# A change to a kernel

A Trainium2 kernel in Tile for eight cores. Each change is traced through the code before it is run; then its result is given, and at the end why.

## The inputs

From the reference program:

~~~python
kernel_name = 'mk_xattn_ffn_d1_seqx_r8_6848a2'
~~~

The reference program's inputs, by name, type and shape, before any split over the cores:

~~~text
x: bfloat16 [4, 256, 256]
ctx_1024: bfloat16 [4, 256, 128]
L0_xattn_in_proj_w: bfloat16 [256, 128]
L0_xattn_conv_w: bfloat16 [256, 4]
L0_xattn_conv_b: bfloat16 [256]
L0_xattn_x_proj_w: bfloat16 [40, 256]
L0_xattn_dt_proj_w: bfloat16 [256, 8]
L0_xattn_dt_proj_b: bfloat16 [256]
L0_xattn_A_log: bfloat16 [256, 16]
L0_xattn_D: bfloat16 [256]
L0_ffn_w_gate: bfloat16 [256, 8]
L0_ffn_w1: bfloat16 [8, 256, 512]
L0_ffn_w3: bfloat16 [8, 256, 512]
L0_ffn_w2: bfloat16 [8, 512, 256]
~~~

## The kernel

This version passes the check below.

~~~python
from contextlib import ExitStack
import concourse.bass as bass
import concourse.tile as tile
from concourse import mybir
from concourse.replica_groups import get_cc_xor_peer_info
F32 = mybir.dt.float32
BF16 = mybir.dt.bfloat16
ACT = mybir.ActivationFunctionType
ALU = mybir.AluOpType
GROUPS = [list(range(8))]
def input_shard_spec():
    ab = ("core_a", "core_b")
    return {
        "x": (ab, "hbm", None),
        "ctx_1024": (ab, None, None),
        "L0_xattn_dt_proj_w": ("hbm", None),
        "L0_xattn_dt_proj_b": ("hbm",),
        "L0_xattn_A_log": ("hbm", None),
        "L0_xattn_D": ("hbm",),
    }
BDVE = (0, 1)
WARM = (1, 1, 1, 2, 2, 2, 2, 0)
def kernel(tc: tile.TileContext, ins: dict, outs: list) -> None:
    nc = tc.nc
    eng = mybir.EngineType
    with (
        tc.sbuf_pool(name="const", bufs=1) as cp,
        tc.sbuf_pool(name="work", bufs=4) as wp,
        tc.manual_schedule(engines={eng.PE, eng.Activation, eng.DVE, eng.Pool, eng.SP}),
    ):
        with ExitStack() as ctx:
            _body(ctx, tc, nc, ins, outs[0], cp, wp)
def _body(ctx, tc, nc, ins, out, cp, wp):
    ctx_sb = cp.tile([128, 2, 128], BF16, name="ctx_sb")
    win_sb = cp.tile([128, 2, 128], BF16, name="win_sb")
    cw_sb = cp.tile([128, 2, 4], BF16, name="cw_sb")
    cb_sb = cp.tile([128, 2], BF16, name="cb_sb")
    xpw_sb = cp.tile([40, 256], BF16, name="xpw_sb")
    dtw_sb = cp.tile([128, 8], BF16, name="dtw_sb")
    dtb_sb = cp.tile([128, 1], BF16, name="dtb_sb")
    alog_sb = cp.tile([128, 16], BF16, name="alog_sb")
    d_sb = cp.tile([128, 1], BF16, name="d_sb")
    x_sb = cp.tile([128, 256], BF16, name="x_sb")
    wg_sb = cp.tile([128, 2, 8], BF16, name="wg_sb")
    w1_sb = cp.tile([128, 8, 2, 512], BF16, name="w1_sb")
    w3_sb = cp.tile([128, 8, 2, 512], BF16, name="w3_sb")
    w2_sb = cp.tile([128, 8, 4, 256], BF16, name="w2_sb")
    nc.sync.dma_start(out=cw_sb[:], in_=ins["L0_xattn_conv_w"].rearrange("(c p) k -> p c k", p=128))
    nc.sync.dma_start(out=win_sb[:], in_=ins["L0_xattn_in_proj_w"].rearrange("(c p) d -> p c d", p=128))
    nc.sync.dma_start(out=ctx_sb[:], in_=ins["ctx_1024"][0].rearrange("(c p) d -> p c d", p=128))
    nc.sync.dma_start(out=xpw_sb[:], in_=ins["L0_xattn_x_proj_w"][:])
    nc.sync.dma_start(out=dtw_sb[:], in_=ins["L0_xattn_dt_proj_w"][:])
    nc.sync.dma_start(out=x_sb[:], in_=ins["x"][0])
    nc.sync.dma_start(out=cb_sb[:], in_=ins["L0_xattn_conv_b"].rearrange("(c p) -> p c", p=128))
    ident = cp.tile([128, 128], BF16, name="ident")
    nc.gpsimd.memset(ident[:], 0.0)
    nc.gpsimd.affine_select(out=ident[:], in_=ident[:], compare_op=ALU.not_equal, fill=1.0, base=0,
                            pattern=[[-1, 128]], channel_multiplier=1)
    nident = cp.tile([128, 128], BF16, name="nident")
    nc.gpsimd.memset(nident[:], 0.0)
    nc.gpsimd.affine_select(out=nident[:], in_=nident[:], compare_op=ALU.not_equal, fill=-1.0, base=0,
                            pattern=[[-1, 128]], channel_multiplier=1)
    nc.sync.dma_start(out=alog_sb[:], in_=ins["L0_xattn_A_log"][:])
    nc.sync.dma_start(out=dtb_sb[:], in_=ins["L0_xattn_dt_proj_b"].rearrange("(p o) -> p o", o=1))
    nc.sync.dma_start(out=d_sb[:], in_=ins["L0_xattn_D"].rearrange("(p o) -> p o", o=1))
    nc.sync.dma_start(out=wg_sb[:], in_=ins["L0_ffn_w_gate"].rearrange("(k p) e -> p k e", p=128))
    for e in range(8):
        nc.sync.dma_start(out=w1_sb[:, e], in_=ins["L0_ffn_w1"][e].rearrange("(k p) i -> p k i", p=128))
        nc.sync.dma_start(out=w3_sb[:, e], in_=ins["L0_ffn_w3"][e].rearrange("(k p) i -> p k i", p=128))
        nc.sync.dma_start(out=w2_sb[:, e], in_=ins["L0_ffn_w2"][e].rearrange("(k p) i -> p k i", p=128))
    slide = cp.tile([128, 248], BF16, name="slide")
    zz = cp.tile([128, 240], BF16, name="zz")
    nc.vector.memset(zz[:], 0.0)
    nc.vector.memset(slide[:], 0.0)
    mhalf = cp.tile([128, 1], F32, name="mhalf")
    nc.vector.memset(mhalf[:], -0.5)
    eps = cp.tile([128, 1], F32, name="eps")
    nc.vector.memset(eps[:], 1e-5)
    hT = cp.tile([128, 260], BF16, name="hT")
    nc.vector.memset(hT[:, 0:4], 0.0)
    dA_bufs = []
    for i in range(4):
        t = cp.tile([128, 2, 256], F32, name=f"dA{i}")
        nc.vector.memset(t[:, :, 0:1], 0.0)
        dA_bufs.append(t)
    gsel = cp.tile([128, 16], BF16, name="gsel")
    e8m = cp.tile([128, 8], BF16, name="e8m")
    cwf = cp.tile([128, 2, 4], F32, name="cwf")
    recv_x = cp.tile([128, 128], BF16, name="recv_x")
    recv_o = [cp.tile([128, n, 256], BF16, name=f"recv_o{i}") for i, n in enumerate((3, 4))]
    for t in recv_o:
        nc.vector.memset(t[:], 0.0)
    scr = cp.tile([128, 1], F32, name="scr")
    nc.scalar.activation(scr[:], mhalf[:], ACT.Silu)
    sel = cp.tile([128, 16, 16, 8], BF16, name="sel")
    nc.gpsimd.tensor_copy(sel[:], nident[:].rearrange("p (g k) -> p g k", k=8).unsqueeze(2).to_broadcast([128, 16, 16, 8]))
    st0 = cp.tile([128, 6], F32, name="st0")
    mv0 = cp.tile([128, 2], F32, name="mv0")
    rs0 = cp.tile([128, 1], F32, name="rs0")
    ve0 = cp.tile([128, 1], F32, name="ve0")
    nb0 = cp.tile([128, 1], F32, name="nb0")
    sz = cp.tile([128, 256], BF16, name="sz")
    wk = cp.tile([128, 2, 4, 128], BF16, name="wk")
    dg = cp.tile([128, 2, 4, 128], BF16, name="dg")
    u = cp.tile([128, 2, 256], BF16, name="u")
    uo = cp.tile([128, 256], BF16, name="uo")
    xpT = cp.tile([128, 2, 40], BF16, name="xpT")
    dtT = cp.tile([8, 128], BF16, name="dtT")
    m_sb = cp.tile([128, 2, 128], BF16, name="m_sb")
    bw = cp.tile([128, 2, 2, 128], BF16, name="bw")
    am = cp.tile([128, 16, 8], BF16, name="am")
    arep = cp.tile([128, 16], F32, name="arep")
    dd = cp.tile([128, 128], BF16, name="dd")
    dd2 = cp.tile([128, 2, 256], BF16, name="dd2")
    bc = cp.tile([128, 2, 256], BF16, name="bc")
    pt = ctx.enter_context(tc.psum_pool(name="pt", bufs=2))
    def small(shape, dtype, name):
        return pt.tile(shape, dtype, name=name, tag="small")
    with tc.psum_pool(name="pro", bufs=1) as pp:
        ht_ps = pp.tile([128, 512], BF16, name="ht_ps")
        wk0_ps = [pp.tile([128, 256], F32, name=f"wk0_ps{i}") for i in range(2)]
        wk1_ps = pp.tile([128, 512], F32, name="wk1_ps")
        xc_ps = [pp.tile([128, 256], F32, name=f"xc_ps{c}") for c in range(2)]
        hT_ps, tp_ps = ht_ps[:, 0:256], ht_ps[:, 256:512]
        warm_ps = small([128, 512], F32, "warm_ps")
        def warm(n, cols):
            for _ in range(n):
                nc.tensor.matmul(warm_ps[:, 0:cols], lhsT=zz[:, 0:128], rhs=zz[:, 0:cols], start=True, stop=True)
        warm(11, 240)
        warm(3, 64)
        mv_ps = small([128, 2, 256], F32, "mv_ps")
        v_ps = mv_ps[:, 1, :]
        with nc.allow_low_precision(reason="0/1 selector"):
            nc.vector.tensor_reduce(out=slide[:, 120:128], in_=ident[:].rearrange("p (n k) -> p k n", k=8),
                                    axis=mybir.AxisListType.X, op=ALU.add)
            nc.vector.tensor_reduce(out=gsel[:], in_=ident[:].rearrange("p (g k) -> p g k", k=8),
                                    axis=mybir.AxisListType.X, op=ALU.add)
        nc.vector.tensor_copy(e8m[:], slide[:, 120:128])
        for c in range(2):
            nc.vector.tensor_tensor(out=dg[:, c], in0=ident[:].unsqueeze(1).to_broadcast([128, 4, 128]),
                                    in1=cw_sb[:, c, :].unsqueeze(2).to_broadcast([128, 4, 128]), op=ALU.mult)
        for i in range(2):
            nc.tensor.matmul(wk0_ps[i][:], lhsT=win_sb[:, 0, :], rhs=dg[:, 0, 2 * i:2 * i + 2].rearrange("p k e -> p (k e)"), start=True, stop=True)
        for c in range(2):
            nc.tensor.transpose(ht_ps[:, c * 128:(c + 1) * 128], ctx_sb[:, c, :], ident[:])
        nc.scalar.copy(wk[:, 0, 0:2].rearrange("p k e -> p (k e)"), wk0_ps[0][:])
        nc.vector.tensor_copy(wk[:, 0, 2:4].rearrange("p k e -> p (k e)"), wk0_ps[1][:])
        nc.scalar.copy(hT[:, 3:259], hT_ps)
        nc.tensor.matmul(wk1_ps[:], lhsT=win_sb[:, 1, :], rhs=dg[:, 1].rearrange("p k e -> p (k e)"), start=True, stop=True)
        nc.tensor.transpose(ht_ps[0:8, 384:512], dtw_sb[:], ident[:])
        nc.scalar.copy(dtT[:], ht_ps[0:8, 384:512])
        nc.vector.tensor_copy(wk[:, 1].rearrange("p k e -> p (k e)"), wk1_ps[:])
        nc.vector.bn_stats(out=st0[:], in_=x_sb[:])
        nc.vector.bn_aggr(out=mv0[:], in_=st0[:])
        nc.vector.tensor_scalar(out=ve0[:], in0=mv0[:, 1:2], scalar1=1e-5, scalar2=None, op0=ALU.add)
        nc.gpsimd.tensor_tensor(out=rs0[:], in0=ve0[:], in1=mhalf[:], op=ALU.pow)
        pid = nc.vector.partition_id()
        half = nc.vector.snap(pid % 2)
        other = nc.vector.snap(1 - half)
        for c in range(2):
            for k in range(4):
                nc.tensor.matmul(xc_ps[c][:], lhsT=wk[:, c, k, :], rhs=hT[:, k:k + 256], start=(k == 0), stop=(k == 3))
            nc.scalar.activation(u[:, c, :], xc_ps[c][:], ACT.Silu, bias=cb_sb[:, c:c + 1])
        for i in range(2):
            nc.tensor.matmul(mv_ps[:, 0, i * 128:(i + 1) * 128], lhsT=xpw_sb[0:8, i * 128:(i + 1) * 128], rhs=dtT[:], start=True, stop=True)
        nc.vector.tensor_copy(m_sb[:].rearrange("p c e -> p (c e)"), mv_ps[:, 0, :])
        for c in range(2):
            nc.tensor.transpose(ht_ps[:, 256 + c * 40:256 + (c + 1) * 40], xpw_sb[:, c * 128:(c + 1) * 128], ident[0:40, 0:40])
        nc.vector.tensor_copy(xpT[:].rearrange("p c k -> p (c k)"), tp_ps[:, 0:80])
        for c in range(2):
            nc.vector.tensor_scalar(out=bw[:, c, 0].rearrange("p (n k) -> p n k", k=8),
                                    in0=xpT[:, c, 8:24].unsqueeze(2).to_broadcast([128, 16, 8]), scalar1=-1.0, scalar2=None, op0=ALU.mult)
            nc.vector.tensor_copy(bw[:, c, 1].rearrange("p (n k) -> p n k", k=8),
                                  xpT[:, c, 24:40].unsqueeze(2).to_broadcast([128, 16, 8]))
        for c in range(2):
            nc.tensor.matmul(v_ps, lhsT=m_sb[:, c, :], rhs=u[:, c, :], start=(c == 0), stop=(c == 1))
        nc.vector.tensor_copy(uo[:], u[:, bass.ds(half, 1), :])
        nc.scalar.activation(dd2[:, 0, :], v_ps, ACT.Softplus, bias=dtb_sb[:])
        bc_ps = small([128, 2, 256], F32, "bc_ps")
        for t in range(2):
            for c in range(2):
                nc.tensor.matmul(bc_ps[:, t, :], lhsT=bw[:, c, t, :], rhs=u[:, c, :], start=(c == 0), stop=(c == 1))
        nc.vector.tensor_tensor(out=am[:], in0=alog_sb[:].unsqueeze(2).to_broadcast([128, 16, 8]),
                                in1=e8m[:].unsqueeze(1).to_broadcast([128, 16, 8]), op=ALU.mult)
        nc.vector.tensor_copy(bc[:], bc_ps[:])
        a_ps = small([128, 16], F32, "a_ps")
        nc.tensor.matmul(a_ps[:], lhsT=am[:].rearrange("p n k -> p (n k)"), rhs=gsel[:], start=True, stop=True)
        nc.vector.tensor_tensor(out=dd2[:, 1, :], in0=dd2[:, 0, :], in1=uo[:], op=ALU.mult)
        nc.scalar.activation(arep[:], a_ps[:], ACT.Exp)
    with tc.psum_pool(name="pbig", bufs=3) as pbig:
        y_ps = small([128, 256], F32, "y_ps")
        reps, cs_t, pend, done_y = {}, {}, [], 0
        def emit_rep(q):
            reps[q] = [pbig.tile([128, 2, 256], F32, name=f"rep{t}") for t in range(2)]
            for t in range(2):
                for i in range(2):
                    nc.tensor.matmul(reps[q][t][:, i, :], lhsT=sel[:, 2 * q + i].rearrange("p n k -> p (n k)"),
                                     rhs=dd2[:, t, :], start=True, stop=True)
        def emit_y(q):
            for i in range(2):
                g = 2 * q + i
                nc.tensor.matmul(y_ps[:], lhsT=slide[:, 120 - 8 * g:248 - 8 * g], rhs=cs_t[q][:, i, :],
                                 start=False, stop=(g == 15))
        def emit_cmul(q, e, gs=(0, 2)):
            if q not in cs_t:
                cs_t[q] = wp.tile([128, 2, 256], BF16, name="cs", bufs=8)
            n = gs[1] - gs[0]
            e.tensor_tensor(out=cs_t[q][:, gs[0]:gs[1], :], in0=s_ts[q][:, gs[0]:gs[1], :],
                            in1=bc[:, 1, :].unsqueeze(1).to_broadcast([128, n, 256]), op=ALU.mult)
        def warm(n, cols):
            for _ in range(n):
                nc.tensor.matmul(warm_ps[:, 0:cols], lhsT=ident[:], rhs=w1_sb[:, 0, 0, 0:cols], start=True, stop=True)
        emit_rep(0)
        emit_rep(1)
        emit_rep(2)
        du_t, b_ts, s_ts = {}, {}, {}
        def emit_du(q):
            du_t[q] = wp.tile([128, 2, 256], BF16, name="du")
            nc.scalar.copy(du_t[q][:], reps[q][1][:])
        def emit_dA(q):
            for i in range(2):
                g = 2 * q + i
                nc.scalar.activation(dA_bufs[q % 4][:, i, 1:256], reps[q][0][:, i, 1:256], ACT.Exp, scale=arep[:, g:g + 1])
        def emit_b(q):
            b_ts[q] = wp.tile([128, 2, 256], BF16, name="b_t")
            (nc.vector if q in BDVE else nc.gpsimd).tensor_tensor(
                out=b_ts[q][:], in0=reps[q][1][:] if q in BDVE else du_t[q][:], in1=bc[:, 0, :].unsqueeze(1).to_broadcast([128, 2, 256]), op=ALU.mult)
        def emit_scan(q):
            s_ts[q] = wp.tile([128, 2, 256], BF16, name="s", bufs=8)
            nc.vector.tensor_tensor_scan(out=s_ts[q][:].rearrange("p g l -> p (g l)"),
                                         data0=dA_bufs[q % 4][:].rearrange("p g l -> p (g l)"),
                                         data1=b_ts[q][:].rearrange("p g l -> p (g l)"), initial=0.0, op0=ALU.mult, op1=ALU.add)
        emit_b(0)
        emit_b(1)
        emit_dA(0)
        emit_dA(1)
        emit_du(2)
        emit_rep(3)
        emit_du(3)
        warm_ps = small([128, 512], F32, "warm_ps")
        pool_order = {0: (2, 3), 1: (4,), 2: (5,), 3: (6, "C1"), 4: (7, "C2"), 5: ("C3",)}
        dve_c = {1: (0,), 4: (4,), 5: (5,), 6: (6,), 7: (7,)}
        y_order = {2: (0,), 4: (1,), 5: (4,), 6: (2, 5), 7: (3,)}
        for q in range(8):
            if q == 1:
                nc.vector.tensor_tensor(out=dd[:], in0=ident[:], in1=d_sb[:].to_broadcast([128, 128]), op=ALU.mult)
                xp = cp.tile([128, 2, 128], BF16, name="xp")
                for i, h in ((0, half), (1, other)):
                    nc.vector.tensor_copy(xp[:, i, :], x_sb[:, bass.ds(h * 128, 128)])
                nc.vector.tensor_scalar(out=nb0[:], in0=mv0[:, 0:1], scalar1=rs0[:], scalar2=-1.0, op0=ALU.mult, op1=ALU.mult)
                nc.tensor.matmul(y_ps[:], lhsT=dd[:], rhs=uo[:], start=True, stop=False)
            emit_scan(q)
            for it in pool_order.get(q, ()):
                if isinstance(it, str):
                    emit_cmul(int(it[1]), nc.gpsimd, (0, 1) if it == "C3" else (0, 2))
                else:
                    if it not in du_t:
                        if it not in reps:
                            emit_rep(it)
                        emit_du(it)
                    emit_b(it)
            if q + 2 < 8:
                if q + 2 not in reps:
                    emit_rep(q + 2)
                emit_dA(q + 2)
            for p in dve_c.get(q, ()):
                emit_cmul(p, nc.vector)
            if q == 6:
                emit_cmul(3, nc.vector, (1, 2))
            if WARM[q]:
                warm(WARM[q], 512)
            for p in y_order.get(q, ()):
                emit_y(p)
        nc.scalar.activation(sz[:], x_sb[:], ACT.Silu, bias=nb0[:], scale=rs0[:])
        emit_y(6)
        emit_y(7)
    bk = ctx.enter_context(tc.psum_pool(name="bk", bufs=6))
    def bank(shape, name):
        return bk.tile(shape, F32, name=name, tag="bank")
    g_own = cp.tile([128, 128], BF16, name="g_own")
    g_oth = cp.tile([128, 128], BF16, name="g_oth")
    nc.vector.tensor_tensor(out=g_oth[:], in0=y_ps[:, bass.ds(other * 128, 128)], in1=sz[:, bass.ds(other * 128, 128)], op=ALU.mult)
    nc.vector.tensor_tensor(out=g_own[:], in0=y_ps[:, bass.ds(half * 128, 128)], in1=sz[:, bass.ds(half * 128, 128)], op=ALU.mult)
    res = [cp.tile([128, 128], BF16, name=f"res{i}") for i in range(2)]
    with tc.collective(replica_groups=GROUPS, shared_outs=[recv_x[:], recv_o[0][:], recv_o[1][:]], sems=3) as cc:
        sx, *so = cc.sems
        for arm in tc.SwitchCoreId([mybir.EngineType.Pool], n=128):
            peer = get_cc_xor_peer_info(arm.logical, 1)
            cc.remote_dma(recv_x[:], g_oth[:], remote_sem=sx, pid=peer.peer_pid, routing_id=peer.peer_routing_id, dma_engine_mask=peer.peer_dma_mask)
            cc.wait_inc(sx, bin(peer.peer_dma_mask).count("1"), acquire=[recv_x[:]])
        st1 = cp.tile([128, 2, 6], F32, name="st1")
        mv1 = cp.tile([128, 2], F32, name="mv1")
        rs1 = cp.tile([128, 1], F32, name="rs1")
        x2_ps = small([128, 2, 128], F32, "x2_ps")
        warm_ps = bank([128, 512], "warm_ps")
        def warm(n, cols):
            for _ in range(n):
                nc.tensor.matmul(warm_ps[:, 0:cols], lhsT=ident[:], rhs=w1_sb[:, 0, 0, 0:cols], start=True, stop=True)
        nc.tensor.matmul(x2_ps[:, 0, :], lhsT=ident[:], rhs=xp[:, 0, :], start=True, stop=False)
        nc.tensor.matmul(x2_ps[:, 0, :], lhsT=g_own[:], rhs=ident[:], start=False, stop=True)
        nc.vector.bn_stats(out=st1[:, 0, :], in_=x2_ps[:, 0, :])
        nc.tensor.matmul(x2_ps[:, 1, :], lhsT=ident[:], rhs=xp[:, 1, :], start=True, stop=False)
        warm(3, 128)
        nc.tensor.matmul(x2_ps[:, 1, :], lhsT=recv_x[:], rhs=ident[:], start=False, stop=True)
        nc.vector.bn_stats(out=st1[:, 1, :], in_=x2_ps[:, 1, :])
        nc.vector.bn_aggr(out=mv1[:], in_=st1[:])
        nc.scalar.activation(rs1[:], mv1[:, 1:2], ACT.Abs_reciprocal_sqrt, bias=eps[:])
        scr2 = cp.tile([128, 1], F32, name="scr2")
        nc.scalar.activation(scr2[:], mhalf[:], ACT.Silu)
        xn = cp.tile([128, 256], BF16, name="xn")
        nc.vector.tensor_scalar(out=xn[:], in0=x2_ps[:].rearrange("p i e -> p (i e)"), scalar1=mv1[:, 0:1], scalar2=rs1[:], op0=ALU.subtract, op1=ALU.mult)
        warm(12, 128)
        xt_ps = small([128, 2, 128], BF16, "xt_ps")
        xT = cp.tile([128, 2, 128], BF16, name="xT")
        for k in range(2):
            nc.tensor.transpose(xt_ps[:, k, :], xn[:, k * 128:(k + 1) * 128], ident[:])
        warm(4, 128)
        nc.vector.tensor_copy(xT[:, bass.ds(half, 1), :], xt_ps[:, 0, :].unsqueeze(1))
        nc.vector.tensor_copy(xT[:, bass.ds(other, 1), :], xt_ps[:, 1, :].unsqueeze(1))
        x2 = cp.tile([128, 256], F32, name="x2")
        for i, h in ((0, half), (1, other)):
            nc.vector.tensor_copy(x2[:, bass.ds(h * 128, 128)], x2_ps[:, i, :])
        a_t, b_t, hh_t = {}, {}, {}
        acc = [None, None]
        def up(e, js=(0, 1, 2, 3)):
            n = len(js) * 128
            a_t[e, js] = bank([128, n], "a")
            b_t[e, js] = bank([128, n], "b")
            for t, w in ((a_t, w1_sb), (b_t, w3_sb)):
                for i, j in enumerate(js):
                    for k in range(2):
                        nc.tensor.matmul(t[e, js][:, i * 128:(i + 1) * 128], lhsT=w[:, e, k, j * 128:(j + 1) * 128],
                                         rhs=xT[:, k, :], start=(k == 0), stop=(k == 1))
        def act(e, js=(0, 1, 2, 3)):
            n = len(js) * 128
            sa = wp.tile([128, n], BF16, name=f"sa{n}")
            nc.scalar.activation(sa[:], a_t[e, js][:], ACT.Silu)
            hh = cp.tile([128, n], BF16, name=f"hh{e}_{js[0]}")
            nc.vector.tensor_tensor(out=hh[:], in0=b_t[e, js][:], in1=sa[:], op=ALU.mult)
            for i, j in enumerate(js):
                hh_t[e, j] = hh[:, i * 128:(i + 1) * 128]
        def down(e, h, pool=small):
            cols = slice(h * 128, (h + 1) * 128)
            o_ps = bank([128, 128], "o") if pool is bank else small([128, 128], F32, "o_ps")
            for j in range(4):
                nc.tensor.matmul(o_ps[:], lhsT=hh_t[e, j], rhs=w2_sb[:, e, j, cols], start=(j == 0), stop=(j == 3))
            src = x2[:, cols] if e == 0 else acc[h][:]
            acc[h] = res[h] if e == 7 else wp.tile([128, 128], F32, name=f"acc{h}")
            nc.vector.scalar_tensor_tensor(out=acc[h][:], in0=o_ps[:], scalar=wt[:, e:e + 1], in1=src, op0=ALU.mult, op1=ALU.add)
        lg_ps = small([128, 8], F32, "lg_ps")
        for k in range(2):
            nc.tensor.matmul(lg_ps[:], lhsT=xT[:, k, :], rhs=wg_sb[:, k, :], start=(k == 0), stop=(k == 1))
        th = cp.tile([128, 8], F32, name="th")
        nc.scalar.activation(th[:], lg_ps[:], ACT.Tanh, scale=1.0 / 30.0)
        up(0)
        m8 = cp.tile([128, 8], F32, name="m8")
        nc.vector.max(out=m8[:], in_=th[:])
        nm = cp.tile([128, 1], F32, name="nm")
        nc.vector.tensor_scalar(out=nm[:], in0=m8[:, 0:1], scalar1=-15.0, scalar2=None, op0=ALU.mult)
        t2 = cp.tile([128, 8], F32, name="t2")
        nc.scalar.activation(t2[:], th[:], ACT.Tanh, scale=15.0, bias=nm[:])
        act(0)
        den = cp.tile([128, 8], F32, name="den")
        nc.vector.tensor_scalar(out=den[:], in0=t2[:], scalar1=-1.0, scalar2=1.0, op0=ALU.mult, op1=ALU.add)
        nc.vector.reciprocal(out=den[:], in_=den[:])
        pr = cp.tile([128, 8], F32, name="pr")
        psum_ = cp.tile([128, 1], F32, name="psum_")
        nc.vector.scalar_tensor_tensor(out=pr[:], in0=t2[:], scalar=1.0, in1=den[:], op0=ALU.add, op1=ALU.mult, accum_out=psum_[:])
        rp = cp.tile([128, 1], F32, name="rp")
        nc.vector.reciprocal(out=rp[:], in_=psum_[:])
        mk = cp.tile([128, 8], F32, name="mk")
        nc.vector.tensor_scalar(out=mk[:], in0=th[:], scalar1=m8[:, 1:2], scalar2=rp[:], op0=ALU.is_ge, op1=ALU.mult)
        wt = cp.tile([128, 8], F32, name="wt")
        nc.vector.tensor_tensor(out=wt[:], in0=mk[:], in1=pr[:], op=ALU.mult)
        up(1)
        act(1)
        up(2)
        for e in range(2, 7):
            act(e)
            down(e - 2, 0)
            down(e - 2, 1)
            if e < 6:
                up(e + 1)
        up(7, (0, 1))
        up(7, (2, 3))
        act(7, (0, 1))
        down(5, 0)
        down(5, 1)
        act(7, (2, 3))
        down(6, 0, bank)
        down(6, 1, bank)
        down(7, 0)
        down(7, 1, bank)
        for arm in tc.SwitchCoreId([mybir.EngineType.Pool], n=128):
            r = arm.logical % 8
            base = arm.logical - r
            if r:
                to = get_cc_xor_peer_info(arm.logical, r)
                far = int(r >= 4)
                for h in range(2):
                    cc.remote_dma(recv_o[far][:, r - (4 if far else 1), h * 128:(h + 1) * 128], res[h][:], remote_sem=so[far],
                                  pid=to.peer_pid, routing_id=to.peer_routing_id, dma_engine_mask=to.peer_dma_mask)
            else:
                for far, ranks in enumerate((range(1, 4), range(4, 8))):
                    total = sum(bin(get_cc_xor_peer_info(base + i, i).peer_dma_mask).count("1") for i in ranks)
                    cc.wait_inc(so[far], 2 * total, acquire=[recv_o[far][:]])
    ov = out.rearrange("b (h p) d -> p (b h) d", p=128)
    nc.sync.dma_start(out=ov[:, 1:4, :], in_=recv_o[0][:])
    nc.sync.dma_start(out=ov[:, 4:8, :], in_=recv_o[1][:])
    for h in range(2):
        nc.scalar.dma_start(out=ov[:, 0, h * 128:(h + 1) * 128], in_=res[h][:])
~~~

## The check

Each version is built for the chip and then run in the instruction-level simulator with its race detector on. The run must end, and the outputs must be finite and agree with the reference within bounds. A version can fail by a data race, a semaphore race, a deadlock, NaN or inf, wrong values, a read of memory that it has not written, or a refusal by the build. The simulator fills memory that was never written with NaN and refuses most reads of bytes that still belong to an earlier tile. Tile gives a tile its slot at its first write; tiles of one tag take their slots in the order in which the code first writes them, while other ready work may be reordered; a deadlock over slots is found when the kernel is built. The race detector takes semaphore waits and drains, with what follows from them, as order. Queue order serves between TensorE's matmuls and transposes, except in the row-tile case below; on another engine it does not order a compute instruction's write after an earlier compute instruction's read, whatever the distance. It also counts as data races, when nothing orders them, two engines on one PSUM bank and 32-partition quadrant, reads included; two matmuls from different row tiles of one tiling mode into one bank and quadrant; and two Pool instructions in which different Q7 cores both read or both write the same 16 partitions, the cores being counted from each operand's start partition. A wait on an engine's compute instruction covers its earlier compute instructions. Most reads of SBUF or PSUM bytes last written under another tensor's name are refused, padding included.

## Change 1, to the kernel above

~~~diff
--- before.py
+++ after.py
@@ -19,6 +19,7 @@
         "L0_xattn_D": ("hbm",),
     }
 BDVE = (0, 1)
+WPRO = (4, 4)
 WARM = (1, 1, 1, 2, 2, 2, 2, 0)
 def kernel(tc: tile.TileContext, ins: dict, outs: list) -> None:
     nc = tc.nc
@@ -88,8 +89,9 @@
     cwf = cp.tile([128, 2, 4], F32, name="cwf")
     recv_x = cp.tile([128, 128], BF16, name="recv_x")
     recv_o = [cp.tile([128, n, 256], BF16, name=f"recv_o{i}") for i, n in enumerate((3, 4))]
-    for t in recv_o:
-        nc.vector.memset(t[:], 0.0)
+    pid = nc.vector.partition_id()
+    half = nc.vector.snap(pid % 2)
+    other = nc.vector.snap(1 - half)
     scr = cp.tile([128, 1], F32, name="scr")
     nc.scalar.activation(scr[:], mhalf[:], ACT.Silu)
     sel = cp.tile([128, 16, 16, 8], BF16, name="sel")
@@ -154,9 +156,8 @@
         nc.vector.bn_aggr(out=mv0[:], in_=st0[:])
         nc.vector.tensor_scalar(out=ve0[:], in0=mv0[:, 1:2], scalar1=1e-5, scalar2=None, op0=ALU.add)
         nc.gpsimd.tensor_tensor(out=rs0[:], in0=ve0[:], in1=mhalf[:], op=ALU.pow)
-        pid = nc.vector.partition_id()
-        half = nc.vector.snap(pid % 2)
-        other = nc.vector.snap(1 - half)
+        for t in recv_o:
+            nc.gpsimd.memset(t[:], 0.0)
         for c in range(2):
             for k in range(4):
                 nc.tensor.matmul(xc_ps[c][:], lhsT=wk[:, c, k, :], rhs=hT[:, k:k + 256], start=(k == 0), stop=(k == 3))
@@ -172,6 +173,7 @@
                                     in0=xpT[:, c, 8:24].unsqueeze(2).to_broadcast([128, 16, 8]), scalar1=-1.0, scalar2=None, op0=ALU.mult)
             nc.vector.tensor_copy(bw[:, c, 1].rearrange("p (n k) -> p n k", k=8),
                                   xpT[:, c, 24:40].unsqueeze(2).to_broadcast([128, 16, 8]))
+        warm(WPRO[0], 128)
         for c in range(2):
             nc.tensor.matmul(v_ps, lhsT=m_sb[:, c, :], rhs=u[:, c, :], start=(c == 0), stop=(c == 1))
         nc.vector.tensor_copy(uo[:], u[:, bass.ds(half, 1), :])
@@ -180,19 +182,20 @@
         for t in range(2):
             for c in range(2):
                 nc.tensor.matmul(bc_ps[:, t, :], lhsT=bw[:, c, t, :], rhs=u[:, c, :], start=(c == 0), stop=(c == 1))
+        warm(WPRO[1], 128)
         nc.vector.tensor_tensor(out=am[:], in0=alog_sb[:].unsqueeze(2).to_broadcast([128, 16, 8]),
                                 in1=e8m[:].unsqueeze(1).to_broadcast([128, 16, 8]), op=ALU.mult)
+        a_ps = mv_ps[:, 0, 0:16]
+        nc.tensor.matmul(a_ps, lhsT=am[:].rearrange("p n k -> p (n k)"), rhs=gsel[:], start=True, stop=True)
+        nc.vector.tensor_tensor(out=dd2[:, 1, :], in0=dd2[:, 0, :], in1=uo[:], op=ALU.mult)
         nc.vector.tensor_copy(bc[:], bc_ps[:])
-        a_ps = small([128, 16], F32, "a_ps")
-        nc.tensor.matmul(a_ps[:], lhsT=am[:].rearrange("p n k -> p (n k)"), rhs=gsel[:], start=True, stop=True)
-        nc.vector.tensor_tensor(out=dd2[:, 1, :], in0=dd2[:, 0, :], in1=uo[:], op=ALU.mult)
-        nc.scalar.activation(arep[:], a_ps[:], ACT.Exp)
+        nc.scalar.activation(arep[:], a_ps, ACT.Exp)
     with tc.psum_pool(name="pbig", bufs=3) as pbig:
         y_ps = small([128, 256], F32, "y_ps")
         reps, cs_t, pend, done_y = {}, {}, [], 0
-        def emit_rep(q):
+        def emit_rep(q, order=(0, 1)):
             reps[q] = [pbig.tile([128, 2, 256], F32, name=f"rep{t}") for t in range(2)]
-            for t in range(2):
+            for t in order:
                 for i in range(2):
                     nc.tensor.matmul(reps[q][t][:, i, :], lhsT=sel[:, 2 * q + i].rearrange("p n k -> p (n k)"),
                                      rhs=dd2[:, t, :], start=True, stop=True)
@@ -211,8 +214,8 @@
             for _ in range(n):
                 nc.tensor.matmul(warm_ps[:, 0:cols], lhsT=ident[:], rhs=w1_sb[:, 0, 0, 0:cols], start=True, stop=True)
         emit_rep(0)
-        emit_rep(1)
-        emit_rep(2)
+        emit_rep(1, (1, 0))
+        emit_rep(2, (1, 0))
         du_t, b_ts, s_ts = {}, {}, {}
         def emit_du(q):
             du_t[q] = wp.tile([128, 2, 256], BF16, name="du")
~~~

### Trace

1. The diff, hunk by hunk.
 - `WPRO = (4, 4)`: a new constant.
 - The `recv_o` memsets leave DVE at the top; `pid`, `half`, `other` (DVE registers) move up to that place.
 - The `recv_o` memsets reappear on Pool after the `pow`.
 - `warm(WPRO[0], 128)`: four matmuls into `warm_ps` (tag "small") before the `v_ps` matmuls.
 - `warm(WPRO[1], 128)`: four more after the `bc_ps` matmuls.
 - `a_ps` becomes `mv_ps[:, 0, 0:16]` instead of its own "small" tile; the `bc` copy moves below the `dd2[:, 1, :]` product on DVE.
 - `emit_rep` gains `order`; groups 1 and 2 write `rep1` before `rep0`.

2. Moved registers. `half` and `other` are snapped on `nc.vector`. Their first use, `uo` from `u[:, bass.ds(half, 1), :]`, is a later DVE instruction, and all other dynamic slices are DVE as well. Moving the snaps earlier on that same engine leaves every use after its definition.

3. Moved memsets. Who writes `recv_o` before the first read? Pool writes both whole tiles, [128, 3, 256] and [128, 4, 256] BF16 in SBUF, which is legal for Pool. The peers' remote writes land under `tc.collective(... shared_outs=[recv_x[:], recv_o[0][:], recv_o[1][:]])`, opened later in the code, so the local memset is a prior access of a shared output. The neighbours on Pool are the `pow` on `rs0` and later the `b_ts` products, on other tiles. No semaphore was hand-written with the removed block; Tile derives the waits. Nothing unwritten arises here.

4. Names in the warm calls. At both calls the `warm` in force is the first definition, with `lhsT=zz[:, 0:128], rhs=zz[:, 0:cols]`; the redefinitions execute later. The closure's `warm_ps` is then the first tile, `small([128, 512], F32, "warm_ps")`. `zz` is [128, 240], so 128 columns fit, and its DVE memset precedes. The operands are legal.

5. Slots of tag "small". The pool is `tc.psum_pool(name="pt", bufs=2)`, one bank per tile. First writes in code order in the prologue:
 - `warm_ps`: at `warm(11, 240)`, slot 0.
 - `mv_ps`: at the `m_sb` product matmuls into `mv_ps[:, 0, ...]`, slot 1.
 - `bc_ps`: third, needing slot 0 or slot 1 back.

 Before the change, the last access of `warm_ps` was `warm(3, 64)`, so slot 0 was free for `bc_ps`; `a_ps` then took slot 1 after Softplus had read `v_ps`. That agrees with two buffers.

6. The same run after the change. Is either slot free when `bc_ps` is first written?
 - Slot 0: `warm_ps` is accessed by `warm(WPRO[0], 128)`, before `bc_ps`, and by `warm(WPRO[1], 128)`, four matmuls after the four `bc_ps` matmuls. A tile's release depends on all its accessors, so slot 0 returns only after those last four.
 - Slot 1: `mv_ps` is read by Softplus through `v_ps`, then written by the `a_ps` matmul and read by `nc.scalar.activation(arep[:], a_ps, ACT.Exp)`. On PE the `a_ps` matmul is written after the `bc_ps` matmuls, so slot 1 returns later still.

 Both slots are held across the first write of `bc_ps`.

7. Could PE issue the second warm group ahead of `bc_ps`? It has no data dependence on `bc_ps`, and a free scheduler could hoist it. The kernel, however, opens `tc.manual_schedule(engines={eng.PE, eng.Activation, eng.DVE, eng.Pool, eng.SP})`, which names PE; read as written, PE's stream keeps code order. Then the first `bc_ps` matmul waits for a slot, slot 0 waits for warm matmuls queued behind it on PE, and slot 1 waits for an `a_ps` matmul also behind it. That is a closed cycle. The implementation of `manual_schedule` is not printed, so hoisting remains the only way out.

8. The `a_ps` alias. Does its `start=True` damage `v_ps` in the same 2 KiB bank? The Trainium skill's PSUM page states that such a first matmul clears the written bits over the bank, not the data, and `v_ps` is already complete (`stop=(c == 1)`). Softplus on ScalarE reads the same bank that TensorE then writes; these belong to one tensor, and Tile serialises same-bank pairs of two engines. Columns 0:16 were earlier read by the `m_sb` copy, another tracked access. `am` and `gsel` are written beforehand. The alias itself gives right values.

9. DVE order. `dd2[:, 1, :]` needs `dd2[:, 0, :]` from Softplus and `uo`; `bc` needs `bc_ps`. Swapping them creates no new need: the first reader of `bc` is `emit_b(0)`, later. `am` still precedes the `a_ps` matmul.

10. `emit_rep` order. `rep0` and `rep1` are separate names and therefore separate tags, three buffers each, six banks. For q = 1 and 2, `rep1` is written before `rep0`; within each tag the order is still q = 0, 1, 2. For q = 3 the default order reuses the slots of q = 0, released by `emit_dA(0)` and `emit_b(0)`, both issued earlier. Each `rep` column half is its own `start=True, stop=True` matmul, so nothing accumulates across the swap. The last group, q = 7, uses the default order as before.

11. Weighing. The register move, memsets, alias, DVE swap and rep order all close. The one fault is the "small" tag: three overlapping tiles on two slots, from `warm(WPRO[1], 128)` standing after the first write of `bc_ps` while `mv_ps` is extended to the Exp. With PE held in written order it occurs on every run, while the kernel is built and before any value is computed. The forecast is a slot deadlock.

Verdict before the run: it deadlocks (chance of passing: 12 in 100).

### Result

The version deadlocked.

~~~text
concourse.bass_interp.DeadlockException: Deadlock detected!
Tile bc_ps_288 (needed by I-289, InstMatmult from kernel.py::184) is waiting for a slot of tag 'small' of pool 'pt' (bufs=2); all of that tag's slots are held by mv_ps_237, warm_ps_222.
If the tiles on a line above must be live at the same time, raise bufs= for their tag or give some of them another tag.
Core 0, ins I-290, InstMatmult from kernel.py::184 deadlocked waiting for instruction I-289, InstMatmult from kernel.py::184 to start in instruction I-290
Core 0, ins I-291, InstMatmult from kernel.py::184 deadlocked waiting for instruction I-290, InstMatmult from kernel.py::184 to start in instruction I-291
Core 0, ins I-293, InstMatmult from kernel.py::130 deadlocked waiting for instruction I-292, InstMatmult from kernel.py::184 to start in instruction I-293
Core 0, ins I-294, InstMatmult from kernel.py::130 deadlocked waiting for instruction I-293, InstMatmult from kernel.py::130 to start in instruction I-294
Core 0, ins I-295, InstMatmult from kernel.py::130 deadlocked waiting for instruction I-294, InstMatmult from kernel.py::130 to start in instruction I-295
Core 0, ins I-298, InstMatmult from kernel.py::189 deadlocked waiting for instruction I-296, InstMatmult from kernel.py::130 to start in instruction I-298
Core 0, ins I-300, InstTensorCopy from kernel.py::191 deadlocked waiting for instruction I-292, InstMatmult from kernels/tile_ow
~~~

## Trying a fix

Step 6 found it: `bc_ps_288` (I-289, line 184) waits on tag 'small', bufs=2, held by `mv_ps_237` and `warm_ps_222`; I-293 to I-295 (line 130) queue behind. The second warm group needs another bank; `wk1_ps`, already copied out, supplies it and frees `warm_ps`.

~~~diff
--- before.py
+++ after.py
@@ -183,5 +183,6 @@
             for c in range(2):
                 nc.tensor.matmul(bc_ps[:, t, :], lhsT=bw[:, c, t, :], rhs=u[:, c, :], start=(c == 0), stop=(c == 1))
-        warm(WPRO[1], 128)
+        for _ in range(WPRO[1]):
+            nc.tensor.matmul(wk1_ps[:, 0:128], lhsT=zz[:, 0:128], rhs=zz[:, 0:128], start=True, stop=True)
         nc.vector.tensor_tensor(out=am[:], in0=alog_sb[:].unsqueeze(2).to_broadcast([128, 16, 8]),
                                 in1=e8m[:].unsqueeze(1).to_broadcast([128, 16, 8]), op=ALU.mult)
~~~

`warm_ps` now ends before `bc_ps` starts, so one slot passes to `bc_ps` while `mv_ps` keeps the other until Exp. The later `warm_ps` and `y_ps` follow on those two slots. `wk1_ps` is 512 columns wide, has no later reader and adds no bank to the eight. Its live range grows up to the opening of `pbig`, which PE order covers. A second fault hidden by the build stop, in the `a_ps` alias or the Pool memsets, remains the main risk. Chance of passing: 88 in 100.

The patched version passed the check.

The run confirms that the redirected second warm group ends the slot deadlock and that no other fault shows in the check; the patched version was not run on a chip. The patch cures the fault for the check. It keeps both groups of four matmuls, the `a_ps` slice and the rest of the change. It gives up only an earlier release of `wk1_ps`. Another place to mend is the `a_ps` line. With a tile of its own there, `warm_ps` would still be held past the first write of `bc_ps`, but `mv_ps` would end at Softplus. By the printed code `bc_ps` could then take the slot of `mv_ps`, and `a_ps` the slot of `warm_ps` after the second warm group. That mend was not run, and it would make the `bc_ps` matmuls wait for Softplus.

## Why change 1 failed

A tile's slot comes back only after its last accessor, and a waiting first write on an engine held in written order cannot be overtaken by an accessor queued behind it. In the earlier passing kernel, `warm_ps` was last written at `warm(3, 64)`, so `bc_ps` took its slot, and `a_ps` was a tile of its own that took the slot of `mv_ps` after Softplus. Change 1 lengthens both lives: `warm(WPRO[1], 128)` holds `warm_ps`, and the `a_ps` slice holds `mv_ps`, each through a matmul that stands behind the first write of `bc_ps` on PE. The cycle needs both, since either slot alone would serve `bc_ps`.

On a chip. The build stops while the instructions are being ordered, so no program exists and nothing reaches a chip.

The trace in hindsight. The forecast was right. Step 6 decided it: both slots held across the first write of `bc_ps`. Step 7 left one doubt, "hoisting remains the only way out", resting on the unprinted implementation of `manual_schedule`; the result settles it, since the warm matmuls wait in written order. The alias, register move, memsets and rep order that the trace closed all remain in the patched version, which passed.

To carry over. When a later write is added to an old pool tile, or a new value is put in a slice of one, count the tiles of that tag live at each first write in between against `bufs`, taking a hand-scheduled engine in written order.
